# A change to a kernel

A Trainium2 kernel in raw Bass. Each change is traced through the code before it is run; then its result is given, and at the end why.

## The inputs

From the reference program:

~~~python
kernel_name = 'mk_hybrid_d2_jaxref_r8_2926e0'
~~~

The reference program's inputs, by name, type and shape:

~~~text
L0_attn_a_x: float32 [1, 2048, 128]
L0_attn_a_w_qkv: float32 [384, 128]
L0_attn_a_w_out: float32 [128, 128]
L0_attn_a_q_norm_w: float32 [8]
L0_attn_a_k_norm_w: float32 [8]
L0_attn_b_W_qk: float32 [128, 256]
L0_attn_b_b_qk: float32 [256]
L0_attn_b_W_v: float32 [128, 256]
L0_attn_b_b_v: float32 [256]
L0_attn_b_W_g: float32 [128, 256]
L0_attn_b_b_g: float32 [256]
L0_attn_b_W_o: float32 [256, 128]
L0_attn_b_b_o: float32 [128]
L0_ffn_Win: float32 [128, 64]
L0_ffn_bin_: float32 [64]
L0_ffn_W1: float32 [64, 16]
L0_ffn_b1: float32 [64, 16]
L0_ffn_W2: float32 [64, 16]
L0_ffn_b2: float32 [64]
L0_ffn_Wout: float32 [64, 128]
L0_ffn_bout: float32 [128]
L1_attn_a_W_qkv: float32 [384, 128]
L1_attn_a_W_out: float32 [128, 128]
L1_attn_b_time_decay: float32 [128]
L1_attn_b_time_first: float32 [128]
L1_attn_b_time_mix_k: float32 [1, 1, 128]
L1_attn_b_time_mix_v: float32 [1, 1, 128]
L1_attn_b_time_mix_r: float32 [1, 1, 128]
L1_attn_b_Wk: float32 [128, 128]
L1_attn_b_Wv: float32 [128, 128]
L1_attn_b_Wr: float32 [128, 128]
L1_attn_b_Wo: float32 [128, 128]
L1_ffn_ln1_w: float32 [128]
L1_ffn_ln1_b: float32 [128]
L1_ffn_ln2_w: float32 [128]
L1_ffn_ln2_b: float32 [128]
L1_ffn_conv_w: float32 [128, 1, 3]
L1_ffn_attn_w: float32 [128, 384]
L1_ffn_proj_w: float32 [128, 128]
L1_ffn_router_w: float32 [128, 4]
L1_ffn_expert_wv: float32 [4, 128, 1024]
L1_ffn_expert_proj: float32 [4, 512, 128]
~~~

## The kernel

This version passes the check below. Parts that the changes do not touch are left out, as marked.

~~~python
import numpy as np
import concourse.bass as bass
from concourse import mybir
from contextlib import ExitStack
F32 = mybir.dt.float32
BF16 = mybir.dt.bfloat16
ACT = mybir.ActivationFunctionType
ALU = mybir.AluOpType
AX = mybir.AxisListType
T, C, H = 2048, 128, 16
P = 128
NT = T // P
D = C // H
BANK = 512
QC = BANK // P
NQ = T // BANK
NEG = -1e30
PARTS = 3
KROWS = PARTS * PARTS * D
SHIFT = 2
VD = 16
HG = 4
# ... lines 23 to 28 left out
        self.sem, self.sent = sem, 0
    def at(self, n):
        return n + self.sent if self.sent else n
    def done(self, n):
        self.sent += n
class Kernel:
    def __init__(self, nc, ctx):
        self.nc, self.ctx, self.counters, self.count = nc, ctx, {}, 0
    def counter(self, name):
        if name not in self.counters:
            self.counters[name] = Counter(self.ctx.enter_context(self.nc.semaphore(name)))
        return self.counters[name]
    def sb(self, name, shape, dtype=F32, ctx=None):
        self.count += 1
        return (ctx or self.ctx).enter_context(self.nc.sbuf_tensor(f"{name}_{self.count}", shape, dtype))
    def ps(self, name, shape, ctx, dtype=F32):
        self.count += 1
        return ctx.enter_context(self.nc.psum_tensor(f"{name}_{self.count}", shape, dtype))
class Chain:
    def __init__(self, eng, counter):
        self.eng, self.counter, self.n = eng, counter, 0
    def __call__(self, ins):
        self.n += 1
        ins.then_inc(self.counter.sem, 1)
        self.eng.wait_ge(self.counter.sem, self.counter.at(self.n))
# ... lines 54 to 58 left out
def load_k(eng, tile, k_dram, g, parts, cols, sig):
    rows = k_dram.rearrange("(g h d) a t -> g (d a) h t", h=HG, d=D)
    for a in parts:
        eng.dma_start(tile[a * PARTS * D:(a + 1) * PARTS * D, :, cols], rows[g][:, :, cols]).then_inc(sig.sem, 16)
def load_q(eng, tile, q_dram, g, which, cols, sig):
    rows = q_dram.rearrange("(h d) a t -> h a d t", d=D)
    for h, a in which:
        at = slice(a * PARTS * D, (a + 1) * PARTS * D)
        eng.dma_start(tile[at, h, cols], bcast(rows[g * HG + h, a][:, cols], 1, PARTS)).then_inc(sig.sem, 16)
Q_ROWS = [(h, a) for a in range(PARTS) for h in range(HG)]
NROWS = PARTS + len(Q_ROWS)
FIRST_COLS, OTHER_COLS, ALL_COLS = slice(0, BANK), slice(BANK, T), slice(0, T)
# ... lines 71 to 76 stand in the diff
        maskf = k.sb("mask_f32", [P, P], F32, ctx)
        tp = k.ps("weight_t", [P, BANK], ctx)
        loaded, turned, kept = k.counter("loaded"), k.counter("weights_turned"), k.counter("weights_kept")
        plain = [
            (w["X"][:], d["x"].rearrange("o (t p) c -> p (o t) c", p=P)),
            (w["raw"][:, 0:3, :], d["L0_attn_a_w_qkv"].rearrange("(b p) c -> p b c", p=P)),
            (w["raw"][:, 3, :], d["L0_attn_a_w_out"]),
# ... lines 84 to 90 left out
        with nc.Block() as block:
            @block.sync
            def _(sp):
                with nc.allow_non_contiguous_dma(reason="per-channel vectors"):
                    for dst, src in plain:
                        sp.dma_start(dst, src).then_inc(loaded.sem, 16)
                sp.wait_ge(loaded.sem, loaded.at(16 * len(plain)))
            @block.tensor
            def _(pe):
                pe.wait_ge(loaded.sem, loaded.at(16 * len(plain)))
                for b in range(QC):
                    ins = nc.tensor.transpose(tp[:, b * P:(b + 1) * P], w["raw"][:, b, :], w["ident"][:])
                ins.then_inc(turned.sem, 1)
            @block.scalar
            def _(act):
                act.wait_ge(turned.sem, turned.at(1))
                nc.scalar.copy(w["wT"][:, 0:QC, :].rearrange("p a b -> p (a b)"), tp[:]).then_inc(kept.sem, 1)
# ... lines 108 to 116 left out
def rest_loads(d, w):
    plain = [
# ... lines 119 to 143 left out
        (w["decay"][:], d["L1_attn_b_time_decay"].rearrange("(c o) -> c o", o=1)),
# ... lines 145 to 150 left out
        (w["attn_w"][:], d["L1_ffn_attn_w"]),
# ... lines 152 to 156 left out
    for half in range(2):
        at = slice(half * M0, half * M0 + M0)
# ... lines 159 to 167 left out
def layer_norm(k, src, dst, ident, dst_t=None, affine=None, eps=1e-5):
    nc = k.nc
    with ExitStack() as ctx:
# ... lines 171 to 175 left out
        tp = k.ps("ln_t", [P, NQ, BANK], ctx)
        step, var_ready, std_ready, scale_ready = (k.counter("ln_" + n) for n in ("step", "var", "std", "scale"))
        names = ("dve", "act")
        rows, turned, kept = ([k.counter(f"ln_{what}_{n}") for n in names] for what in ("rows", "turned", "kept"))
        half = NQ // 2
        with nc.Block() as block:
            @block.vector
            def _(dve):
# ... lines 184 to 194 left out
                for q in range(half):
# ... lines 196 to 198 left out
                    ins.then_inc(rows[0].sem, 1)
                if dst_t is not None:
                    for q in range(half):
                        dve.wait_ge(turned[0].sem, turned[0].at(q + 1))
                        out = dst_t[:, q * BANK:(q + 1) * BANK]
                        if affine is None:
                            nc.vector.tensor_copy(out, tp[:, q, :]).then_inc(kept[0].sem, 1)
                        else:
                            nc.vector.tensor_scalar(out, tp[:, q, :], affine[0][:, 0:1], affine[1][:, 0:1], ALU.mult, ALU.add).then_inc(kept[0].sem, 1)
            @block.scalar
            def _(act):
# ... lines 210 to 212 left out
                for q in range(half, NQ):
                    for i in range(QC * q, QC * q + QC):
                        ins = nc.scalar.activation(dst[:, i, :], src[:, i, :], ACT.Identity, bias=shift[:, i:i + 1], scale=rstd[:, i:i + 1])
                    ins.then_inc(rows[1].sem, 1)
                if dst_t is not None:
                    for q in range(half, NQ):
                        act.wait_ge(turned[1].sem, turned[1].at(q - half + 1))
                        out = dst_t[:, q * BANK:(q + 1) * BANK]
                        if affine is None:
                            nc.scalar.copy(out, tp[:, q, :]).then_inc(kept[1].sem, 1)
                        else:
                            nc.scalar.activation(out, tp[:, q, :], ACT.Identity, bias=affine[1][:, 0:1], scale=affine[0][:, 0:1]).then_inc(kept[1].sem, 1)
            @block.tensor
            def _(pe):
                if dst_t is not None:
                    for n in range(half):
                        for who in range(2):
                            q = n + who * half
                            pe.wait_ge(rows[who].sem, rows[who].at(n + 1))
                            for i in range(QC):
                                ins = nc.tensor.transpose(tp[:, q, i * P:(i + 1) * P], dst[:, QC * q + i, :], ident[:])
# ... lines 234 to 237 left out
        for who in range(2):
            rows[who].done(half)
# ... lines 240 to 242 left out
def transpose_stage(k, jobs, ident):
    nc = k.nc
    with ExitStack() as ctx:
        tp = k.ps("turn", [P, 4, BANK], ctx)
        turned, kept = k.counter("turned"), k.counter("turn_kept")
        units = [(src, dst, q) for src, dst in jobs for q in range(src.shape[1] // QC)]
        with nc.Block() as block:
            @block.tensor
            def _(pe):
                for n, (src, dst, q) in enumerate(units):
                    if n >= 4:
                        pe.wait_ge(kept.sem, kept.at(n - 3))
                    for i in range(QC):
                        ins = nc.tensor.transpose(tp[:, n % 4, i * P:(i + 1) * P], src[:, QC * q + i, :], ident[:])
                    ins.then_inc(turned.sem, 1)
            @block.scalar
            def _(act):
                for n, (src, dst, q) in enumerate(units):
                    act.wait_ge(turned.sem, turned.at(n + 1))
                    nc.scalar.copy(dst[:, q * BANK:(q + 1) * BANK], tp[:, n % 4, :]).then_inc(kept.sem, 1)
        turned.done(len(units))
        kept.done(len(units))
def output_stage(k, w, pairs, x, turns=()):
    nc = k.nc
    with ExitStack() as ctx:
        src_t = [k.sb(f"turned{n}", [P, T], F32, ctx) for n in range(len(pairs))]
        tp = k.ps("turn", [P, 4, BANK], ctx)
# ... lines 270 to 275 left out
        with nc.Block() as block:
            @block.tensor
            def _(pe):
                def turn(n):
                    if n >= 4:
                        pe.wait_ge(kept.sem, kept.at(n - 3))
                    for i in range(QC):
                        ins = nc.tensor.transpose(tp[:, n % 4, i * P:(i + 1) * P], units[n][0][:, i, :], w["ident"][:])
# ... lines 284 to 302 left out
            def _(act):
                for n, (_, dst) in enumerate(units):
                    act.wait_ge(turned.sem, turned.at(n + 1))
                    nc.scalar.copy(dst, tp[:, n % 4, :]).then_inc(kept.sem, 1)
# ... lines 307 to 315 left out
def project_stage(k, jobs, add_to=False):
    nc = k.nc
    with ExitStack() as ctx:
        out = k.ps("project", [P, 8, BANK], ctx)
        ready, kept = k.counter("projected"), k.counter("project_kept")
        units = [(job, i) for i in range(NT) for job in jobs]
        with nc.Block() as block:
# ... lines 323 to 333 left out
            def _(dve):
                for n, ((chunks, dst, bias), i) in enumerate(units):
                    width = chunks[0][1].shape[-1]
                    dve.wait_ge(ready.sem, ready.at(n + 1))
                    o = out[:, n % 8, 0:width]
                    if add_to:
                        ins = nc.vector.tensor_tensor(dst[:, i, :], o, dst[:, i, :], ALU.add)
                    elif bias is not None:
                        ins = nc.vector.tensor_tensor(dst[:, i, :], o, bias, ALU.add)
                    else:
                        ins = nc.vector.tensor_copy(dst[:, i, :], o)
# ... lines 345 to 351 stand in the diff
    units = [(job, i) for i in range(NT) for job in jobs]
# ... lines 353 to 363 stand in the diff
        loaded = k.counter("loaded")
        projected, evacuated = k.counter("qkv_projected"), k.counter("qkv_evacuated")
        ready = [k.counter(f"qk_ready_{n}") for n in "qk"]
        rounded = [k.counter(f"part_rounded{a}") for a in range(2)]
# ... lines 368 to 375 stand in the diff
            tables = {n: (k.sb(f"cos_{n}", [P, NT, D], F32, ctx), k.sb(f"sin_{n}", [P, NT, D], F32, ctx)) for n in "qk"}
            sq = k.sb("qk_squared", [P, 2, QC, 2 * C], F32, ctx)
            ms = k.sb("qk_mean_square", [P, NQ, QC, 2, H], F32, ctx)
            rms = k.sb("qk_inv_rms", [P, NQ, QC, 2, H], F32, ctx)
            weighted, squared, ms_ready, rms_ready, inverted = (k.counter("qk_" + n) for n in ("tables", "squared", "ms", "rms", "inverted"))
        counts = []
        def tiles(c):
            return slice(QC * c, QC * c + QC)
        def x_of(s, c):
            return qkv[:, tiles(c), s * C:(s + 1) * C]
        def wait_raw(eng, c):
            eng.wait_ge(evacuated.sem, evacuated.at(NU * c + NU))
        def rotate(eng, chain, s, c, tmp):
# ... lines 389 to 391 left out
            eng.tensor_tensor(ws[:, :, :, 0:half], xs[:, :, :, half:], bcast(sin[:, :, 0:half], 2, H), ALU.mult)
            chain(eng.tensor_tensor(ws[:, :, :, half:], xs[:, :, :, 0:half], bcast(sin[:, :, half:], 2, H), ALU.mult))
            chain(eng.tensor_tensor(xs, xs, bcast(cos, 2, H), ALU.mult))
            return eng.tensor_tensor(x_of(s, c), x_of(s, c), tmp, ALU.add)
        def make_ready(eng, chain, s, c, tmp):
            if mode == "decay":
                xs = x_of(s, c).rearrange("p t (h d) -> p t h d", d=D)
                table = w["qdecay" if s == 0 else "kdecay"][:, tiles(c), :]
                last = eng.tensor_tensor(xs, xs, bcast(table, 3, D), ALU.mult)
            else:
                if c > 0:
                    eng.wait_ge(ready[s].sem, ready[s].at(c))
                last = rotate(eng, chain, s, c, tmp)
            if norm:
# ... lines 406 to 408 left out
        def normalise(eng, s, c):
            xs = x_of(s, c).rearrange("p t (h d) -> p t h d", d=D)
            eng.tensor_tensor(xs, xs, bcast(rms[:, c, :, s, :], 3, D), ALU.mult).then_inc(ready[s].sem, 1)
        with nc.Block() as block:
            @block.tensor
            def _(pe):
# ... lines 415 to 424 left out
                def turn(c):
                    for a in range(PARTS):
                        if c > 0:
                            pe.wait_ge(copied[a].sem, copied[a].at(c))
                        for s in range(2):
# ... lines 430 to 433 left out
                            for i in range(QC):
                                ins = nc.tensor.transpose(tp[a][:, s, i * P:(i + 1) * P], parts[:, c % 2, s, a, i, :], w["ident16"][:])
                        ins.then_inc(turned[a].sem, 1)
                for n in range(NQ + 2):
                    if n < NQ:
                        project(n)
                    if n >= 2:
# ... lines 441 to 447 stand in the diff
                    c = n - 1
                    if 0 <= c < NQ:
                        for s in range(2):
                            act.wait_ge(ready[s].sem, ready[s].at(c + 1))
                            if c >= 2:
                                act.wait_ge(turned[0].sem, turned[0].at(c - 1))
                            nc.scalar.copy(parts[:, c % 2, s, 0], x_of(s, c)).then_inc(rounded[0].sem, 1)
                    if n < NQ and not biased:
                        for u in range(NU * n, NU * n + NU):
                            (_, dst, _), i = units[u]
                            act.wait_ge(projected.sem, projected.at(u + 1))
                            nc.scalar.copy(dst[:, i, :], out[u % BANKS][:, 0:dst.shape[-1]]).then_inc(evacuated.sem, 1)
                    if n < NQ and norm:
# ... lines 461 to 463 left out
                        nc.scalar.activation(sq[:, n % 2], qkv[:, tiles(n), 0:2 * C], ACT.Square).then_inc(squared.sem, 1)
                    if 0 <= c < NQ:
                        for s in range(2):
# ... lines 467 to 469 left out
                            nc.scalar.copy(parts[:, c % 2, s, 1], rest[:, c % 2, s]).then_inc(rounded[1].sem, 1)
                    if n < NQ and norm:
                        act.wait_ge(ms_ready.sem, ms_ready.at(n + 1))
                        nc.scalar.sqrt(rms[:, n], ms[:, n]).then_inc(rms_ready.sem, 1)
                    if n >= 2:
                        for a in act_copies:
                            copy_out(act, nc.scalar.copy, a, n - 2)
            def cut_rest(eng, ops, s, c):
                if 0 <= c < NQ:
                    eng.wait_ge(rounded[0].sem, rounded[0].at(2 * c + s + 1))
                    ops.tensor_tensor(rest[:, c % 2, s], x_of(s, c), parts[:, c % 2, s, 0], ALU.subtract).then_inc(left[s].sem, 1)
            def cut_last(eng, ops, s, c):
                if 0 <= c < NQ:
                    eng.wait_ge(rounded[1].sem, rounded[1].at(2 * c + s + 1))
                    if c >= 2:
                        eng.wait_ge(turned[2].sem, turned[2].at(c - 1))
                    ops.tensor_tensor(parts[:, c % 2, s, 2], rest[:, c % 2, s], parts[:, c % 2, s, 1], ALU.subtract).then_inc(left[s].sem, 1)
            @block.vector
            def _(dve):
                chain = Chain(dve, step_v)
                if norm:
# ... lines 491 to 495 left out
                for n in range(NQ + 2):
                    cut_rest(dve, nc.vector, 0, n - 1)
                    if n < NQ:
# ... lines 499 to 503 left out
                        if norm:
# ... lines 505 to 511 left out
                    if n < NQ and norm:
# ... lines 513 to 516 left out
                    if n >= 2:
                        for a in range(PARTS):
# ... lines 519 to 522 left out
            def _(pool):
                chain = Chain(pool, step_p)
                if norm:
                    pool.wait_ge(weighted.sem, weighted.at(1))
                for n in range(NQ + 1):
                    cut_rest(pool, nc.gpsimd, 1, n - 1)
                    if n < NQ:
                        wait_raw(pool, n)
                        if norm:
# ... lines 532 to 534 left out
                    if n < NQ and norm:
# ... lines 536 to 539 left out
            def _(sp):
                if rows:
                    pad_rows(sp, w, *rows, padded)
                with nc.allow_non_contiguous_dma(reason="per-channel vectors"):
                    for dst, src in loads:
                        sp.dma_start(dst, src).then_inc(loaded.sem, 16)
                for c in range(NQ):
                    for a in range(PARTS):
# ... lines 548 to 560 stand in the diff
        projected.done(len(units))
        evacuated.done(len(units))
        for a in range(2):
            ready[a].done(NQ)
            rounded[a].done(2 * NQ)
            left[a].done(2 * NQ)
# ... lines 567 to 574 stand in the diff
            weighted.done(1)
            for sig in (squared, ms_ready, rms_ready, inverted):
                sig.done(NQ)
UNITS = [(g, j if g % 2 == 0 else NQ - 1 - j) for g in range(NG) for j in range(NQ)]
LOAD_STEPS = 10
def attention_plan():
    steps = [(u, kt) for u, (_, j) in enumerate(UNITS) for kt in range(QC * (j + 1))]
# ... lines 582 to 595 left out
    ring, at = [], 0
# ... lines 597 to 615 left out
def attention_stage(k, w, v, parts_dram, first_rows, scale, y):
# ... lines 617 to 622 left out
    with ExitStack() as ctx:
# ... lines 624 to 629 left out
        mxt = k.sb("row_max_turned", [SHIFT * HG * QC, 2, P], BF16, ctx)
        ot = k.sb("out_turned", [P, BANK], F32, ctx)
        masked = k.sb("masked_scores", [P, 2, BANK], F32, ctx)
        rden = k.sb("inv_denominator", [P, 2, QC, HG], F32, ctx)
        ring = [k.ps(f"stat{n}", [P, BANK], ctx) for n in range(RBANKS)]
        sc = [k.ps(f"score{n}", [P, 2, BANK], ctx) for n in range(2)]
        acc = k.ps("pv", [P, BANK], ctx)
# ... lines 637 to 642 stand in the diff
        max_step, max_ready = k.counter("max_step"), k.counter("row_max_ready")
        scored, expd, pv_done = k.counter("scores_ready"), k.counter("probs_ready"), k.counter("pv_done")
        out_copied, cut = k.counter("pv_copied_out"), k.counter("probs_masked")
        v_cleared, v_ready, acc_cleared = k.counter("v_cleared"), k.counter("v_ready"), k.counter("acc_cleared")
        NL = NROWS * 16
        NPOOL = 5 * 16
        OWN = [n for n, item in enumerate(RING) if item[2] == "max" and item[4][2] == UNITS[item[3]][1]]
# ... lines 650 to 655 left out
        with nc.Block() as block:
            @block.sync
            def _(sp):
                def load_group(g):
                    if g >= GBUFS:
                        sp.wait_ge(scored.sem, scored.at(2 * LAST[(g - GBUFS + 1) * NQ - 1] + 2))
                        sp.dma_start(uq[g % GBUFS][KROWS:ROWS].rearrange("r h t -> r (h t)"), w["pad"][0].partition_broadcast(SHIFT)).then_inc(cleared[g % GBUFS].sem, 16)
                    load_k(sp, uk[g % GBUFS], parts_dram[1], g, range(PARTS), ALL_COLS, loaded[g % GBUFS])
                    load_q(sp, uq[g % GBUFS], parts_dram[0], g, Q_ROWS, ALL_COLS, loaded[g % GBUFS])
                def load_shift(u):
                    at = [n for n, item in enumerate(RING) if item[2] == "shift" and item[3] == u][0]
                    g, j = UNITS[u]
                    sp.wait_ge(stat_used.sem, stat_used.at(at + 1))
# ... lines 669 to 674 stand in the diff
                pad_rows(sp, w, uq[1], uk[1], padded[1])
                load_group(1)
                todo = [(item[0], 1, item[3]) for item in RING if item[2] == "shift" and item[3] > 0]
                todo += [(LAST[(g - GBUFS + 1) * NQ - 1] + 1, 0, g) for g in range(GBUFS, NG)]
                for _, is_shift, what in sorted(todo):
                    if is_shift:
                        load_shift(what)
                    else:
                        load_group(what)
# ... lines 684 to 689 stand in the diff
                        pool.wait_ge(expd.sem, expd.at(2 * t + hp + 1))
                        tile = probs[:, (2 * t + hp) % PSLOTS, :, 0:P]
# ... lines 692 to 697 stand in the diff
                def copy_out(u):
                    act.wait_ge(pv_done.sem, pv_done.at(LAST[u] + 1))
                    if u >= 1:
                        at = [n for n, item in enumerate(RING) if item[2] == "out" and item[3] == u - 1][0]
                        act.wait_ge(stat_full.sem, stat_full.at(at + 1))
                    nc.scalar.copy(ot[:], acc[:]).then_inc(out_copied.sem, 1)
                for t in range(NS):
# ... lines 705 to 715 left out
            def _(pe):
# ... lines 717 to 725 left out
                def shift_unit(n, u):
                    rows = SHIFT * HG * QC
                    nc.tensor.transpose(ring[n % RBANKS][0:rows, 0:P // 2].bitcast(BF16), mxb[:, u % 2, :], w["ident16"][:]).then_inc(stat_full.sem, 1)
# ... lines 729 to 732 left out
                def fill_ring(t, half):
                    for n, (at, which, kind, u, arg) in enumerate(RING):
                        if (at, which) != (t, half):
                            continue
                        if kind == "max" and arg == (0, 0, 0):
                            g = UNITS[u][0]
                            if u == 0:
                                pe.wait_ge(begun.sem, begun.at(NL))
# ... lines 741 to 804 left out
            def _(dve):
# ... lines 806 to 833 left out
                def shift_unit(n, u):
                    if u >= 2:
                        dve.wait_ge(shift_in[u % 2].sem, shift_in[u % 2].at(HG * 16 * (u // 2)))
                    rows = mxt.shape[0]
                    nc.vector.tensor_copy(mxt[:, u % 2, :], ring[n % RBANKS][0:rows, 0:P // 2].bitcast(BF16)).then_inc(stat_used.sem, 1)
# ... lines 839 to 853 left out
        begun.done(NL)
        by_pool.done(NPOOL)
        for sig in padded:
            sig.done(2 * 16)
# ... lines 858 to 861 left out
        for sig in shift_in:
            sig.done(HG * 16 * NU // 2)
# ... lines 864 to 872 left out
        for sig in (v_cleared, v_ready, acc_cleared):
            sig.done(1)
def spline_ffn_stage(k, w, xn_t, x):
    nc = k.nc
    HALF = T // 2
    with ExitStack() as ctx:
# ... lines 879 to 885 left out
        with nc.Block() as block:
            @block.tensor
            def _(pe):
                for c in range(2):
                    for half in range(2):
                        ins = nc.tensor.matmul(sp_in[half * M0:half * M0 + M0, c, :], w["Win"][:],
                                               xn_t[:, half * HALF + c * BANK:half * HALF + (c + 1) * BANK], start=True, stop=True,
# ... lines 893 to 895 left out
                for q in range(NQ):
                    half = q // 2
                    at = slice(half * M0, half * M0 + M0)
# ... lines 899 to 941 left out
def chunk_stage(k, w, kk, v, q_t, k_t, width, keep, out, inner=True):
# ... lines 943 to 947 left out
    with ExitStack() as ctx:
# ... lines 949 to 967 left out
        with nc.Block() as block:
# ... lines 969 to 990 left out
            def _(pe):
                def scores(i, slot, first=False):
# ... lines 993 to 996 left out
                    if inner:
# ... lines 998 to 1000 left out
                        for b in range(NB):
                            rows = slice(b * QC * D, (b + 1) * QC * D)
                            nc.tensor.matmul(st_ps[b][:], kts[rows, slot, :], qx[rows, slot, :, :].rearrange("p j t -> p (j t)"),
# ... lines 1004 to 1015 left out
                def finish(i, slot, first_two=False):
# ... lines 1017 to 1020 left out
                    if inner:
                        pe.wait_ge(pv_copied.sem, pv_copied.at(i + 1))
                        rows = w["ident"][:].rearrange("p (g e) -> p g e", e=32)[:, :, 0:width]
                        for j in range(H // QC):
                            ins = nc.tensor.matmul(o[:, j * QC * width:(j + 1) * QC * width].rearrange("p (g e) -> p g e", e=width),
                                                   ot[:, j * P:(j + 1) * P], rows, start=False, stop=j == H // QC - 1)
# ... lines 1027 to 1076 left out
            def _(act):
# ... lines 1078 to 1082 left out
                def copy_pv(i, first=False):
# ... lines 1084 to 1086 left out
                    nc.scalar.copy(ot[:], pv_ps[:]).then_inc(pv_copied.sem, 1)
                def take_out(i, par):
                    act.wait_ge(o_ready.sem, o_ready.at(i + 1))
                    nc.scalar.copy(out[:, bass.ds(i, 1), :], o_ps[par][:, 0:VW]).then_inc(o_used.sem, 1)
# ... lines 1091 to 1093 left out
                def stage_v(i, slot):
                    nc.scalar.copy(vs[:, slot, :, 0:width], v[:, bass.ds(i, 1), :].rearrange("p o (h e) -> p (o h) e", e=width)).then_inc(staged_v.sem, 1)
# ... lines 1096 to 1129 left out
def linear_features_stage(k, w, qkv, v9):
    nc = k.nc
    with ExitStack() as ctx:
# ... lines 1133 to 1137 left out
        with nc.Block() as block:
            @block.vector
            def _(dve):
                chain = Chain(dve, step)
                for n in range(2):
                    nc.vector.tensor_scalar(low[:, :, n * C:(n + 1) * C], qkv[:, :, n * C:(n + 1) * C], 0.0, None, ALU.min).then_inc(clipped.sem, 1)
                for n in range(2):
                    dve.wait_ge(exped.sem, exped.at(n + 1))
                    part = qkv[:, :, n * C:(n + 1) * C]
                    chain(nc.vector.scalar_tensor_tensor(part, part, 0.0, low[:, :, n * C:(n + 1) * C], ALU.max, ALU.add))
                chain(nc.vector.tensor_scalar(qkv[:, :, 0:C], qkv[:, :, 0:C], float(D) ** -0.5, None, ALU.mult))
                counts.append(chain.n)
            @block.scalar
            def _(act):
# ... lines 1152 to 1156 left out
                for i in range(SHARE, NT):
                    ins = nc.scalar.copy(v9[:, i, :].rearrange("p (h e) -> p h e", e=D + 1)[:, :, 0:D],
                                         qkv[:, i, 2 * C:3 * C].rearrange("p (h d) -> p h d", d=D))
                ins.then_inc(v_act.sem, 1)
            @block.gpsimd
            def _(pool):
                nc.gpsimd.memset(v9[:], 1.0).then_inc(v_step.sem, 1)
                pool.wait_ge(v_step.sem, v_step.at(1))
                for i in range(SHARE):
                    ins = nc.gpsimd.tensor_copy(v9[:, i, :].rearrange("p (h e) -> p h e", e=D + 1)[:, :, 0:D],
                                                qkv[:, i, 2 * C:3 * C].rearrange("p (h d) -> p h d", d=D))
# ... lines 1168 to 1189 left out
def retention_heads_stage(k, w, v, parts_dram, part, diag, ret):
# ... lines 1191 to 1195 left out
        at = 0 if i < 5 else LONG
# ... lines 1197 to 1204 left out
    with ExitStack() as ctx:
# ... lines 1206 to 1210 left out
        ot = k.sb("own_out_turned", [P, BANK], F32, ctx)
        a_ps = [k.ps(f"abs_act_ps{n}", [P, LONG], ctx) for n in range(2)]
        d_ps = [k.ps(f"abs_dve_ps{n}", [P, BANK], ctx) for n in range(DRING)]
        o_ps = k.ps("own_out_ps", [P, BANK], ctx)
        loaded = [k.counter(f"ret_rows_loaded{n}") for n in range(2)]
        a_full, a_used, d_full, d_used = (k.counter("abs_" + n) for n in ("act_full", "act_used", "dve_full", "dve_used"))
        v_ready, abs_ready = k.counter("ret_v_ready"), k.counter("own_abs_ready")
# ... lines 1218 to 1223 stand in the diff
        order = []
        for n in range(NV):
            order += [("a", m) for m in range(n * NA // NV, (n + 1) * NA // NV)]
            order.append(("d", n))
        PV_AT, TURN_AT, READ_AT = 8, 14, 16
        COPY_AT = (PV_AT + NQ) * NA // NV
        with nc.Block() as block:
            @block.sync
            def _(sp):
                def body(h, par, first=False):
                    if not first:
                        sp.wait_ge(a_full.sem, a_full.at(h * NA - NA))
                        sp.wait_ge(d_full.sem, d_full.at(h * NV - NV))
                    for a in range(PARTS):
                        if first and a == PARTS - 1:
                            sp.wait_ge(q_padded.sem, q_padded.at(par + 1))
                            sp.wait_ge(k_padded.sem, k_padded.at(par + 1))
# ... lines 1241 to 1246 stand in the diff
                    for par in range(2):
                        body(2 * n + par, par)
            @block.gpsimd
            def _(pool):
                for par in range(2):
                    nc.gpsimd.memset(km[PADDED, par, :], 0.0).then_inc(k_padded.sem, 1)
                    pool.wait_ge(k_padded.sem, k_padded.at(par + 1))
# ... lines 1254 to 1276 left out
            def _(pe):
                def own_out(h, par, piece, first=False):
# ... lines 1279 to 1283 left out
                    for i in range(piece * QC, piece * QC + QC):
                        j, g, at = i // QC, i % QC, slice(i * P, (i + 1) * P)
# ... lines 1286 to 1335 left out
            def _(act):
                act.wait_ge(cleared.sem, cleared.at(1))
                def copy_out(h):
# ... lines 1339 to 1341 left out
                    nc.scalar.copy(ot[:], o_ps[:]).then_inc(o_copied.sem, 1)
# ... lines 1343 to 1445 left out
def rwkv_stage(k, w, xn_t, out_t):
    nc = k.nc
    with ExitStack() as ctx:
# ... lines 1449 to 1466 left out
        with nc.Block() as block:
            @block.vector
            def _(dve):
                chain = Chain(dve, step)
                chain(nc.vector.tensor_scalar(om[:], w["mix"][:], -1.0, 1.0, ALU.mult, ALU.add))
                for n in range(3):
                    dve.wait_ge(scaled.sem, scaled.at(n + 1))
                    nc.vector.scalar_tensor_tensor(xm[:, n, 1:], xn_t[:, 0:T - 1], om[:, n:n + 1], xm[:, n, 1:],
# ... lines 1475 to 1513 left out
            def _(pe):
                for n in range(3):
                    pe.wait_ge(mixed.sem, mixed.at(n + 1))
                    for q in range(NQ):
# ... lines 1518 to 1520 left out
                        nc.tensor.matmul(ps[:, u % 4, :], w["wT"][:, 8 + n, :], xm[:, n, q * BANK:(q + 1) * BANK],
                                         start=True, stop=True).then_inc(fed.sem, 1)
            @block.scalar
            def _(act):
                nc.scalar.activation(wneg[:], w["decay"][:], ACT.Exp).then_inc(w_ready.sem, 1)
                for n in range(3):
                    nc.scalar.activation(xm[:, n, :], xn_t[:], ACT.Copy, scale=w["mix"][:, n:n + 1]).then_inc(scaled.sem, 1)
# ... lines 1528 to 1530 left out
                nc.scalar.activation(wt[:], xn_t[:], ACT.Identity, bias=wneg[:, 0:1], scale=0.0).then_inc(w_ready.sem, 1)
                for u in range(3 * NQ):
                    act.wait_ge(fed.sem, fed.at(u + 1))
                    dst = kvr[:, u // NQ, (u % NQ) * BANK:(u % NQ + 1) * BANK]
                    if u < 2 * NQ:
                        nc.scalar.copy(dst, ps[:, u % 4, :]).then_inc(kept.sem, 1)
# ... lines 1537 to 1553 left out
        for sig in (max_ready, den_ready, num_ready, add_ready):
            sig.done(1)
        exps.done(4)
def conv_stage(k, w, h_t, hc_t):
# ... lines 1558 to 1560 left out
    with nc.Block() as block:
        @block.vector
        def _(dve):
            chain = Chain(dve, step)
            chain(nc.vector.tensor_scalar(hc_t[:], h_t[:], w["conv_w"][:, 2:3], None, ALU.mult))
            for tap in (1, 0):
                lag = 2 - tap
                chain(nc.vector.scalar_tensor_tensor(hc_t[:, lag:], h_t[:, 0:T - lag], w["conv_w"][:, tap:tap + 1], hc_t[:, lag:], ALU.mult, ALU.add))
# ... lines 1569 to 1677 left out
def store_stage(k, x, out):
    nc = k.nc
    stored = k.counter("stored")
    with nc.Block() as block:
        @block.sync
        def _(sp):
            sp.dma_start(out.rearrange("o (t p) c -> p (o t) c", p=P), x[:]).then_inc(stored.sem, 16)
            sp.wait_ge(stored.sem, stored.at(16))
# ... lines 1686 to 1691 stand in the diff
    output_stage(k, w, [(y, wo)], x, turns)
def spline_layer(k, w, x):
    with ExitStack() as ctx:
        xn = k.sb("xn", [P, NT, C], F32, ctx)
        xn_t = k.sb("xn_t", [P, T], F32, ctx)
        layer_norm(k, x, xn, w["ident"], xn_t)
        spline_ffn_stage(k, w, xn_t, x)
def retention_layer(k, w, x, parts_dram):
# ... lines 1700 to 1711 stand in the diff
        with ExitStack() as inner:
            q_t = k.sb("ret_q_t", [P, T], F32, inner)
            transpose_stage(k, [(qkv[:, :, 0:C], q_t)], w["ident"])
            chunk_stage(k, w, qkv[:, :, C:2 * C], qkv[:, :, 2 * C:], q_t, None, VD, w["bd16"][:], ret, inner=False)
        retention_heads_stage(k, w, qkv[:, :, 2 * C:], parts_dram, part, diag, ret)
        retention_norm_stage(k, w, part, diag, ret, gate, x)
        output_stage(k, w, [(gate[:, :, b * C:(b + 1) * C], w["w_o_r"][:, b, :]) for b in range(2)], x)
def linear_layer(k, w, x):
    with ExitStack() as ctx:
        xn_t = k.sb("xn_t", [P, T], F32, ctx)
        with ExitStack() as inner:
            xn = k.sb("xn", [P, NT, C], F32, inner)
            layer_norm(k, x, xn, w["ident"], xn_t)
        with ExitStack() as inner:
            qkv = k.sb("lin_qkv", [P, NT, 3 * C], F32, inner)
            v9 = k.sb("v9", [P, NT, H * (D + 1)], F32, inner)
            project_stage(k, [([(xn_t, w["wT"][:, 4:7, :].rearrange("p b c -> p (b c)"))], qkv, None)])
            linear_features_stage(k, w, qkv, v9)
            q_t = xn_t
            k_t = k.sb("lin_k_t", [P, T], F32, inner)
            transpose_stage(k, [(qkv[:, :, 0:C], q_t), (qkv[:, :, C:2 * C], k_t)], w["ident"])
            chunk_stage(k, w, qkv[:, :, C:2 * C], v9, q_t, k_t, D + 1, w["bd9"][:], v9)
            linear_divide_stage(k, v9, qkv[:, :, 0:C])
            output_stage(k, w, [(qkv[:, :, 0:C], w["wT"][:, 7, :])], x)
def rwkv_layer(k, w, x):
    with ExitStack() as ctx:
        xn_t = k.sb("xn_t", [P, T], F32, ctx)
        out_t = k.sb("rwkv_t", [P, T], F32, ctx)
        with ExitStack() as inner:
            xn = k.sb("xn", [P, NT, C], F32, inner)
            layer_norm(k, x, xn, w["ident"], xn_t)
        rwkv_stage(k, w, xn_t, out_t)
        project_stage(k, [([(out_t, w["wT"][:, 11, :])], x, None)], add_to=True)
def conv_moe_layer(k, w, x, parts_dram):
    nc = k.nc
    with ExitStack() as ctx:
        y = k.sb("moe_y", [P, NT, C], F32, ctx)
# ... lines 1749 to 1755 stand in the diff
                    h = k.sb("ln1", [P, NT, C], F32, norm)
# ... lines 1757 to 1763 stand in the diff
            h_t = k.sb("ln2_t", [P, T], F32, inner)
            layer_norm(k, y, h, w["ident"], h_t, affine=(w["ln2_w"], w["ln2_b"]))
            experts_stage(k, w, h_t, y, x)
def build(nc, d, out):
    ctx = ExitStack()
    with ctx:
        k = Kernel(nc, ctx)
        w = {name: k.sb(name, shape, dtype) for name, shape, dtype in [
            ("X", [P, NT, C], F32), ("wT", [P, 12, C], F32), ("ident", [P, P], F32), ("ident16", [P, P], BF16),
# ... lines 1773 to 1780 left out
            ("mix", [P, 3], F32), ("decay", [P, 1], F32), ("first", [P, 1], F32),
            ("ln1_w", [P, 1], F32), ("ln1_b", [P, 1], F32), ("ln2_w", [P, 1], F32), ("ln2_b", [P, 1], F32),
            ("conv_w", [P, 3], F32), ("attn_w", [P, 3 * C], F32), ("proj_w", [P, C], F32), ("router", [P, E], F32),
            ("expert_wv", [P, E, 2 * DFF], F32), ("expert_proj", [P, E, DFF // P, C], F32)]}
        parts_dram = [nc.dram_tensor(f"{n}_parts", (C, PARTS, T), BF16, kind="Internal").ap() for n in "qk"]
        x = w["X"]
        w["pad"] = d["c_pad"].bitcast(BF16)
# ... lines 1788 to 1800 stand in the diff
        retention_layer(k, w, x, parts_dram)
        spline_layer(k, w, x)
        linear_layer(k, w, x)
        conv_moe_layer(k, w, x, parts_dram)
        rwkv_layer(k, w, x)
        conv_moe_layer(k, w, x, parts_dram)
        store_stage(k, x, out)
# ... lines 1808 to 1849 left out
~~~

## The check

Each version is built for the chip and then run in the instruction-level simulator with its race detector on. The run must end, and the outputs must be finite and agree with the reference within bounds. A version can fail by a data race, a semaphore race, a deadlock, NaN or inf, wrong values, a read of memory that it has not written, or a refusal by the build. The simulator fills memory that was never written with NaN and refuses most reads of bytes that still belong to an earlier tile.

## Change 1, to the kernel above

~~~diff
--- before.py
+++ after.py
@@ -71,6 +71,11 @@
 def pad_rows(eng, w, q_tile, k_tile, sig):
     for n, tile in enumerate((q_tile, k_tile)):
         eng.dma_start(tile[KROWS:P].rearrange("r h t -> r (h t)"), w["pad"][n].partition_broadcast(P - KROWS)).then_inc(sig.sem, 16)
+def parts_stored(k):
+    return [k.counter(f"parts_stored{c}") for c in range(NQ)]
+def wait_parts(eng, stored):
+    for sig in stored:
+        eng.wait_ge(sig.sem, sig.at(0))
 def load_stage(k, d, w):
     nc = k.nc
     with ExitStack() as ctx:
@@ -345,7 +350,7 @@
                     ins.then_inc(kept.sem, 1)
         ready.done(len(units))
         kept.done(len(units))
-def qkv_stage(k, w, jobs, qkv, parts_dram, mode, loads=(), rows=None):
+def qkv_stage(k, w, jobs, qkv, parts_dram, mode, turned_sb, loads=(), rows=None):
     nc = k.nc
     half = D // 2
     BANKS = 4
@@ -353,11 +358,11 @@
     NU = len(jobs) * QC
     norm = mode == "norm"
     biased = jobs[0][2] is not None
+    ROWS_AFTER = [slice(0, 3), slice(3, 7), slice(7, 9), slice(9, len(Q_ROWS))]
     act_copies = (0, 1, 2) if mode == "decay" else (0, 2)
     with ExitStack() as ctx:
         parts = k.sb("parts", [P, 2, 2, PARTS, QC, C], BF16, ctx)
         rest = k.sb("parts_rest", [P, 2, 2, QC, C], F32, ctx)
-        turned_sb = k.sb("parts_t", [P, 2, PARTS, T], BF16, ctx)
         work = k.sb("rope_work", [P, 2, QC, C], F32, ctx)
         out = [k.ps(f"project{n}", [P, BANK], ctx) for n in range(BANKS)]
         tp = [k.ps(f"parts_turn{a}", [P, 2, BANK], ctx, BF16) for a in range(PARTS)]
@@ -368,8 +373,8 @@
         left = [k.counter(f"part_left_{n}") for n in "qk"]
         turned = [k.counter(f"part_turned{a}") for a in range(PARTS)]
         copied = [k.counter(f"part_copied{a}") for a in range(PARTS)]
-        stored, step_v, step_p = k.counter("parts_stored"), k.counter("qk_step_dve"), k.counter("qk_step_pool")
-        stored_first = k.counter("first_parts_stored")
+        step_v, step_p = k.counter("qk_step_dve"), k.counter("qk_step_pool")
+        stored = parts_stored(k)
         begun, padded = k.counter("first_block_loaded"), k.counter("rows_padded0")
         tables = {n: (w["cos"], w["sin"]) for n in "qk"}
         if norm:
@@ -441,7 +446,9 @@
                         turn(n - 2)
             def copy_out(eng, copy, a, c):
                 eng.wait_ge(turned[a].sem, turned[a].at(c + 1))
-                copy(turned_sb[:, :, a, c * BANK:(c + 1) * BANK], tp[a][:]).then_inc(copied[a].sem, 1)
+                if c >= 2:
+                    eng.wait_ge(stored[c - 2].sem, stored[c - 2].at(2 * 16))
+                copy(turned_sb[:, c % 2, :, a, :], tp[a][:]).then_inc(copied[a].sem, 1)
             @block.scalar
             def _(act):
                 for n in range(NQ + 2):
@@ -548,13 +555,12 @@
                         sp.wait_ge(copied[a].sem, copied[a].at(c + 1))
                     cols = slice(c * BANK, (c + 1) * BANK)
                     for s in range(2):
-                        sp.dma_start(parts_dram[s][:, :, cols], turned_sb[:, s, :, cols]).then_inc((stored if c else stored_first).sem, 16)
-                    if c == 0:
-                        sp.wait_ge(stored_first.sem, stored_first.at(16 * 2))
-                        if rows:
-                            load_k(sp, rows[1], parts_dram[1], 0, range(PARTS), cols, begun)
-                            load_q(sp, rows[0], parts_dram[0], 0, Q_ROWS, cols, begun)
-                sp.wait_ge(stored.sem, stored.at(16 * 2 * (NQ - 1)))
+                        sp.dma_start(parts_dram[s][:, :, cols], turned_sb[:, c % 2, s]).then_inc(stored[c].sem, 16)
+                    if rows:
+                        if c == 0:
+                            sp.wait_ge(stored[0].sem, stored[0].at(2 * 16))
+                            load_k(sp, rows[1], parts_dram[1], 0, range(PARTS), FIRST_COLS, begun)
+                        load_q(sp, rows[0], parts_dram[0], 0, Q_ROWS[ROWS_AFTER[c]], FIRST_COLS, begun)
                 if loads:
                     sp.wait_ge(loaded.sem, loaded.at(16 * len(loads)))
         loaded.done(16 * len(loads))
@@ -567,8 +573,8 @@
         for a in range(PARTS):
             turned[a].done(NQ)
             copied[a].done(NQ)
-        stored_first.done(16 * 2)
-        stored.done(16 * 2 * (NQ - 1))
+        for sig in stored:
+            sig.done(2 * 16)
         step_v.done(counts[0])
         step_p.done(counts[1])
         if norm:
@@ -637,6 +643,7 @@
         loaded, begun = [k.counter(f"group_loaded{b}") for b in range(GBUFS)], k.counter("first_block_loaded")
         cleared = [k.counter(f"shift_rows_cleared{b}") for b in range(GBUFS)]
         by_pool = k.counter("rows_loaded_by_pool")
+        stored = parts_stored(k)
         padded = [k.counter(f"rows_padded{b}") for b in range(GBUFS)]
         shift_in = [k.counter(f"shift_rows_loaded{n}") for n in range(2)]
         stat_full, stat_used = k.counter("stat_bank_full"), k.counter("stat_bank_used")
@@ -669,6 +676,7 @@
                     for h in range(HG):
                         rows = uq[g % GBUFS][KROWS:ROWS, h, j * BANK:(j + 1) * BANK].rearrange("n (i q) -> n i q", q=P)
                         sp.dma_start(rows, mxt[h * SHIFT * QC:(h + 1) * SHIFT * QC, u % 2, :]).then_inc(shift_in[u % 2].sem, 16)
+                wait_parts(sp, stored)
                 load_k(sp, uk[0], parts_dram[1], 0, range(PARTS), OTHER_COLS, loaded[0])
                 load_q(sp, uq[0], parts_dram[0], 0, Q_ROWS[0:2], OTHER_COLS, loaded[0])
                 load_shift(0)
@@ -684,6 +692,7 @@
             @block.gpsimd
             def _(pool):
                 nc.gpsimd.memset(v9[:], 1.0).then_inc(v_cleared.sem, 1)
+                wait_parts(pool, stored)
                 load_q(pool, uq[0], parts_dram[0], 0, Q_ROWS[7:], OTHER_COLS, by_pool)
                 for n, t in enumerate(DIAG):
                     for hp in range(2):
@@ -692,6 +701,7 @@
                         nc.gpsimd.affine_select(tile, tile, [[0, 2], [1, P]], ALU.is_ge, 0.0, base=0, channel_multiplier=-1).then_inc(cut.sem, 1)
             @block.scalar
             def _(act):
+                wait_parts(act, stored)
                 load_q(act, uq[0], parts_dram[0], 0, Q_ROWS[2:7], OTHER_COLS, loaded[0])
                 act.wait_ge(v_cleared.sem, v_cleared.at(1))
                 nc.scalar.copy(v9[:, :, :, 0:D], v[:, :, 2 * C:3 * C].rearrange("p t (h d) -> p t h d", d=D)).then_inc(v_ready.sem, 1)
@@ -1218,6 +1228,7 @@
         o_ready, o_used, cleared = k.counter("own_out_ready"), k.counter("own_out_used"), k.counter("abs_cleared")
         o_copied, o_turned = k.counter("own_out_copied"), k.counter("own_out_turned")
         q_padded, k_padded = k.counter("ret_q_padded"), k.counter("ret_k_padded")
+        stored = parts_stored(k)
         PADDED = slice(64, P)
         NL = 2 * PARTS * 16
         q_rows, k_rows = (parts_dram[s].rearrange("(h d) a t -> h a d t", d=D) for s in range(2))
@@ -1241,6 +1252,7 @@
                         at = slice(a * PARTS * D, (a + 1) * PARTS * D)
                         sp.dma_start(qm[at, par, :], bcast(q_rows[h, a], 0, PARTS)).then_inc(loaded[par].sem, 16)
                         sp.dma_start(km[at, par, :], k_rows[h]).then_inc(loaded[par].sem, 16)
+                wait_parts(sp, stored)
                 body(0, 0, first=True)
                 body(1, 1, first=True)
                 with sp.Fori(1, H // 2) as n:
@@ -1686,6 +1698,8 @@
     stored.done(16)
 def first_group_rows(k, ctx):
     return [k.sb(f"first_group_{what}", [P, HG, T], BF16, ctx) for what in "qk"]
+def turned_parts(k, ctx):
+    return k.sb("parts_t", [P, 2, 2, PARTS, BANK], BF16, ctx)
 def softmax_layer(k, w, qkv, wo, parts_dram, rows, x, turns=()):
     y = qkv[:, :, 0:C]
     attention_stage(k, w, qkv, parts_dram, rows, float(D) ** -0.5, y)
@@ -1700,12 +1714,13 @@
     with ExitStack() as ctx:
         qkv = k.sb("ret_qkv", [P, NT, BANK], F32, ctx)
         gate = k.sb("ret_gate", [P, NT, H * VD], F32, ctx)
+        parts_t = turned_parts(k, ctx)
         with ExitStack() as inner:
             xn = k.sb("xn", [P, NT, C], F32, inner)
             xn_t = k.sb("xn_t", [P, T], F32, inner)
             layer_norm(k, x, xn, w["ident"], xn_t)
             jobs = [([(xn_t, w["w_qkv_r"][:])], qkv, w["b_qkv_r"][:]), ([(xn_t, w["w_g"][:])], gate, w["b_g"][:])]
-            qkv_stage(k, w, jobs, qkv, parts_dram, "decay")
+            qkv_stage(k, w, jobs, qkv, parts_dram, "decay", parts_t)
         part = k.sb("abs_part", [P, H, NT, 3], F32, ctx)
         diag = k.sb("abs_diag", [P, H, NT], F32, ctx)
         ret = k.sb("ret_out", [P, NT, H * VD], F32, ctx)
@@ -1749,7 +1764,7 @@
         layer_norm(k, x, y, w["ident"])
         with ExitStack() as inner:
             qkv = k.sb("qkv", [P, NT, 3 * C], F32, inner)
-            rows = first_group_rows(k, inner)
+            rows, parts_t = first_group_rows(k, inner), turned_parts(k, inner)
             with ExitStack() as first:
                 hc_t = k.sb("conv_t", [P, T], F32, first)
                 with ExitStack() as norm:
@@ -1757,7 +1772,7 @@
                     h_t = k.sb("ln1_t", [P, T], F32, norm)
                     layer_norm(k, y, h, w["ident"], h_t, affine=(w["ln1_w"], w["ln1_b"]))
                     conv_stage(k, w, h_t, hc_t)
-                qkv_stage(k, w, [([(hc_t, w["attn_w"][:])], qkv, None)], qkv, parts_dram, "rope", rows=rows)
+                qkv_stage(k, w, [([(hc_t, w["attn_w"][:])], qkv, None)], qkv, parts_dram, "rope", parts_t, rows=rows)
             softmax_layer(k, w, qkv, w["proj_w"][:], parts_dram, rows, y)
         with ExitStack() as inner:
             h = k.sb("ln2", [P, NT, C], F32, inner)
@@ -1788,13 +1803,13 @@
         with ExitStack() as inner:
             w["raw"] = k.sb("raw_weights", [P, 12, C], F32, inner)
             qkv = k.sb("qkv", [P, NT, 3 * C], F32, inner)
-            rows = first_group_rows(k, inner)
+            rows, parts_t = first_group_rows(k, inner), turned_parts(k, inner)
             with ExitStack() as first:
                 xn = k.sb("xn", [P, NT, C], F32, first)
                 xn_t = k.sb("xn_t", [P, T], F32, first)
                 load_stage(k, d, w)
                 layer_norm(k, x, xn, w["ident"], xn_t)
-                qkv_stage(k, w, [([(xn_t, w["wT"][:, 0:3, :].rearrange("p b c -> p (b c)"))], qkv, None)], qkv, parts_dram, "norm", rest_loads(d, w), rows)
+                qkv_stage(k, w, [([(xn_t, w["wT"][:, 0:3, :].rearrange("p b c -> p (b c)"))], qkv, None)], qkv, parts_dram, "norm", parts_t, rest_loads(d, w), rows)
             turns = [(w["raw"][:, b:b + QC, :], w["wT"][:, b:b + QC, :].rearrange("p a b -> p (a b)")) for b in (QC, 2 * QC)]
             softmax_layer(k, w, qkv, w["wT"][:, 3, :], parts_dram, rows, x, turns)
         spline_layer(k, w, x)
~~~

### Trace

1. Hunks in order.
 - New `parts_stored` (NQ counters `parts_stored0..3`) and `wait_parts`, which waits each for `sig.at(0)`.
 - `qkv_stage`: takes `turned_sb` as an argument, adds `ROWS_AFTER`, drops its own `[P, 2, PARTS, T]` tile.
 - `stored` becomes a list; `stored_first` goes.
 - `copy_out`: gains a wait from `c >= 2` and writes slot `c % 2`.
 - SP loop: stores from slot `c % 2`, increments `stored[c]`, spreads the q loads over four trips, loses the final wait.
 - `done` accounting per counter.
 - `attention_stage`: `wait_parts` on SP, Pool and Activation.
 - `retention_heads_stage`: `wait_parts` on SP.
 - `turned_parts` tile `[P, 2, 2, PARTS, BANK]` in the three callers.

2. Shapes and partitions. `turned_sb[:, c % 2, :, a, :]` is [128, 2, 512], the same as `tp[a]` = [P, 2, BANK] BF16. `turned_sb[:, c % 2, s]` is [128, 3, 512], matching `parts_dram[s][:, :, cols]` with T cut to 512. The copy is still Scalar or Vector from PSUM to SBUF, and the partition dim stays first. All legal.

3. Does the two-slot buffer get overwritten while a store still reads it? c = 0 writes slot 0, c = 1 slot 1, without waits. c = 2 writes slot 0 after `eng.wait_ge(stored[0].sem, stored[0].at(32))`; c = 3 writes slot 1 after `stored[1]`. Each counter takes exactly two DMAs of 16, s = 0 and s = 1, so 32 means that both have landed in full. The Trainium skill's DMA page says that only the full 16 shows that a DMA's data has landed, and that two DMAs sharing a semaphore can mislead a partial wait; here every wait is for the complete sum. The wait is inside `copy_out`, so each engine calling it carries it. Vector's call is in left-out lines; any call through `copy_out` has the wait. The slots are safe.

4. Is the store reading finished data? SP waits `copied[a].at(c + 1)` for all three a before trip c, as before, and those increments sit on the copies. Yes.

5. Can the new wait close a cycle? Activation at n = 4 (c = 2) needs `stored[0]`. SP posts it after `copied[0..2]` reach 1, which Activation and Vector do in their n = 2 trip, two iterations earlier. SP's only wait in between is `stored[0].at(32)` on its own issued DMAs; load issues wait on nothing. At n = 5, `stored[1]` needs copies of c = 1, done at n = 3. Vector waiting at n = 4 for `stored[0]` needs Activation's n = 2 copies, which depend on work of earlier trips. PE's `turn(c)` needs `copied[a].at(c)`, again earlier. In "decay" mode Activation copies all three and SP has no `rows`, so the argument is simpler. No cycle.

6. First-block loads. `Q_ROWS` has PARTS·HG = 12 entries; the slices are 3 + 4 + 2 + 3 = 12 without overlap. With three `load_k` DMAs that makes 15 = NROWS, so `begun` climbs 240, equal to `NL = NROWS * 16`, and PE waits `begun.at(NL)`. Trips 1 to 3 read `parts_dram[0]` columns 0–511, whose stores SP waited for at c = 0 through `stored[0]`; later stores write columns 512 and up. `FIRST_COLS` is slice(0, 512), the earlier `cols` at c = 0. Destination rows are 0–71; `pad_rows` writes 72–127. Nothing collides.

7. The removed wait: `sp.wait_ge(stored.sem, ...)` covered c = 1..3 before the stage ended. Who now relies on it? First, DRAM readers in attention: SP reads OTHER_COLS after `wait_parts(sp, stored)`, and `load_group(1)` comes later on SP; Pool's `load_q` and Activation's `load_q` each follow their own `wait_parts`. Retention's printed reads are in SP's `body`, whose first calls follow `wait_parts(sp, stored)`; the loop is behind it in SP order.

8. Value of those waits: `done` adds 32 after each `qkv_stage`, so `at(0)` is 32 in layer 0, then 64 in retention, 96 and 128 in the two MoE layers. `at` returns n + sent when sent is nonzero. Each wait is therefore for everything issued so far, not zero, since every reader stage is built after its `qkv_stage`.

9. Second dependent of the removed wait: the source buffer must live until the stores end. `parts_t` is entered in `inner` (build and MoE) or `ctx` (retention), outside the scopes freed after `qkv_stage`. In build and MoE it is released after `softmax_layer`, where three engines wait. In retention it lasts until the layer's end, with SP's wait in `retention_heads_stage` before that. The buffers freed at stage end (`parts`, `rest`, `work` and, in "norm" mode, the tables, `sq`, `ms` and `rms`) are not DMA sources.

10. Third: DRAM rewritten by the next layer, and the counter raised again. SP issues the next stores only after its own `wait_parts` of the former layer, so no write-after-write and no increment of two generations mixing. The old reads of `parts_dram` end by waits that the diff leaves (`begun` is awaited by PE; others partly left out).

11. Do the stages between qkv and retention_heads touch the pending stores? `transpose_stage` and `chunk_stage` use `qkv`, `q_t` and new tiles, all allocated while `parts_t` is held. No overlap.

12. Space. The tile shrinks from 24576 B to 2·2·3·512·2 = 12288 B, so qkv stages fall by 12 KiB, while attention and the later retention stages grow by 12 KiB. The passing layer-0 qkv stage held about 16 KiB of xn/xn_t, 12 parts, 8 rest, 24 turned, 4 work, 8 `sq` and some 6 of tables: 78 KiB over raw, qkv and rows. Attention swaps these for a second 32 KiB group and smaller tiles; `PSLOTS` and others are left out, so the total cannot be formed. The retention heads hold 80 KiB of outer tiles against roughly 140 KiB in that old layer-0 peak. A refusal is possible but unsupported.

13. Semaphores: four names replace two, so two more; the full count is not printed. No name collides with `store_stage`'s "stored".

14. Weighing: the riskiest new access is the cross-stage store of blocks 1 to 3 against attention's reads, closed by `wait_parts` on each of the three issuing engines; slot reuse is closed by `stored[c - 2].at(2 * 16)`. No fault found; the remaining doubt is unseen space. The forecast is a pass.

Verdict before the run: it passes the check (chance of passing: 88 in 100).

### Result

The version passed the check. It also gave the right result on a Trainium2 chip.

## Why change 1 passed

A near version failed with a data race:

~~~text
RaceCondition: Single-core race (core 0)
WRITE(v_ones_78) without proper synchronization with prior op READ(parts_t_59) that updates parts_stored to 32, but this WRITE only waited on parts_stored >= 0. The prior op is SDMA packets on HWDGE queue of SP (qSPDynamicHW) engines 0,1,2,3,4,5,6,7,8,9,10,11,12,13,14,15 (#78 on engine 0).
Prior Instruction I-715 :  SP DMACopy out=[dt.bfloat16@k_parts_set+512:[[2048, 384], [1, 1], [1, 512]]] in=[dt.bfloat16@parts_t_59_set+6656:[[12288, 128], [2048, 3], [1, 512]]] queue=qSPDynamicHW mode=Copy oob_is_err=True cce_op=AluOpType.bypass single_packet=False ant_dge_precooked=False  update:S[parts_stored]+=16
[cut]
~~~

From that version to this one (the hunks that bear on the fault; 9 others are left out):

~~~diff
--- before.py
+++ after.py
@@ -346,5 +351,5 @@
         ready.done(len(units))
         kept.done(len(units))
-def qkv_stage(k, w, jobs, qkv, parts_dram, mode, loads=(), rows=None):
+def qkv_stage(k, w, jobs, qkv, parts_dram, mode, turned_sb, loads=(), rows=None):
     nc = k.nc
     half = D // 2
@@ -354,9 +359,9 @@
     norm = mode == "norm"
     biased = jobs[0][2] is not None
+    ROWS_AFTER = [slice(0, 3), slice(3, 7), slice(7, 9), slice(9, len(Q_ROWS))]
     act_copies = (0, 1, 2) if mode == "decay" else (0, 2)
     with ExitStack() as ctx:
         parts = k.sb("parts", [P, 2, 2, PARTS, QC, C], BF16, ctx)
         rest = k.sb("parts_rest", [P, 2, 2, QC, C], F32, ctx)
-        turned_sb = k.sb("parts_t", [P, 2, PARTS, T], BF16, ctx)
         work = k.sb("rope_work", [P, 2, QC, C], F32, ctx)
         out = [k.ps(f"project{n}", [P, BANK], ctx) for n in range(BANKS)]
@@ -549,10 +556,10 @@
                     cols = slice(c * BANK, (c + 1) * BANK)
                     for s in range(2):
-                        sp.dma_start(parts_dram[s][:, :, cols], turned_sb[:, s, :, cols]).then_inc((stored if c else stored_first).sem, 16)
-                    if c == 0:
-                        sp.wait_ge(stored_first.sem, stored_first.at(16 * 2))
-                        if rows:
-                            load_k(sp, rows[1], parts_dram[1], 0, range(PARTS), cols, begun)
-                            load_q(sp, rows[0], parts_dram[0], 0, Q_ROWS, cols, begun)
+                        sp.dma_start(parts_dram[s][:, :, cols], turned_sb[:, c % 2, s]).then_inc(stored[c].sem, 16)
+                    if rows:
+                        if c == 0:
+                            sp.wait_ge(stored[0].sem, stored[0].at(2 * 16))
+                            load_k(sp, rows[1], parts_dram[1], 0, range(PARTS), FIRST_COLS, begun)
+                        load_q(sp, rows[0], parts_dram[0], 0, Q_ROWS[ROWS_AFTER[c]], FIRST_COLS, begun)
                 if loads:
                     sp.wait_ge(loaded.sem, loaded.at(16 * len(loads)))
@@ -686,5 +693,5 @@
             def _(pool):
                 nc.gpsimd.memset(v9[:], 1.0).then_inc(v_cleared.sem, 1)
-                pool.wait_ge(stored.sem, stored.at(0))
+                wait_parts(pool, stored)
                 load_q(pool, uq[0], parts_dram[0], 0, Q_ROWS[7:], OTHER_COLS, by_pool)
                 for n, t in enumerate(DIAG):
@@ -1692,4 +1699,6 @@
 def first_group_rows(k, ctx):
     return [k.sb(f"first_group_{what}", [P, HG, T], BF16, ctx) for what in "qk"]
+def turned_parts(k, ctx):
+    return k.sb("parts_t", [P, 2, 2, PARTS, BANK], BF16, ctx)
 def softmax_layer(k, w, qkv, wo, parts_dram, rows, x, turns=()):
     y = qkv[:, :, 0:C]
@@ -1706,4 +1715,5 @@
         qkv = k.sb("ret_qkv", [P, NT, BANK], F32, ctx)
         gate = k.sb("ret_gate", [P, NT, H * VD], F32, ctx)
+        parts_t = turned_parts(k, ctx)
         with ExitStack() as inner:
             xn = k.sb("xn", [P, NT, C], F32, inner)
@@ -1711,5 +1721,5 @@
             layer_norm(k, x, xn, w["ident"], xn_t)
             jobs = [([(xn_t, w["w_qkv_r"][:])], qkv, w["b_qkv_r"][:]), ([(xn_t, w["w_g"][:])], gate, w["b_g"][:])]
-            qkv_stage(k, w, jobs, qkv, parts_dram, "decay")
+            qkv_stage(k, w, jobs, qkv, parts_dram, "decay", parts_t)
         part = k.sb("abs_part", [P, H, NT, 3], F32, ctx)
         diag = k.sb("abs_diag", [P, H, NT], F32, ctx)
@@ -1755,5 +1765,5 @@
         with ExitStack() as inner:
             qkv = k.sb("qkv", [P, NT, 3 * C], F32, inner)
-            rows = first_group_rows(k, inner)
+            rows, parts_t = first_group_rows(k, inner), turned_parts(k, inner)
             with ExitStack() as first:
                 hc_t = k.sb("conv_t", [P, T], F32, first)
@@ -1763,5 +1773,5 @@
                     layer_norm(k, y, h, w["ident"], h_t, affine=(w["ln1_w"], w["ln1_b"]))
                     conv_stage(k, w, h_t, hc_t)
-                qkv_stage(k, w, [([(hc_t, w["attn_w"][:])], qkv, None)], qkv, parts_dram, "rope", rows=rows)
+                qkv_stage(k, w, [([(hc_t, w["attn_w"][:])], qkv, None)], qkv, parts_dram, "rope", parts_t, rows=rows)
             softmax_layer(k, w, qkv, w["proj_w"][:], parts_dram, rows, y)
         with ExitStack() as inner:
@@ -1794,5 +1804,5 @@
             w["raw"] = k.sb("raw_weights", [P, 12, C], F32, inner)
             qkv = k.sb("qkv", [P, NT, 3 * C], F32, inner)
-            rows = first_group_rows(k, inner)
+            rows, parts_t = first_group_rows(k, inner), turned_parts(k, inner)
             with ExitStack() as first:
                 xn = k.sb("xn", [P, NT, C], F32, first)
@@ -1800,5 +1810,5 @@
                 load_stage(k, d, w)
                 layer_norm(k, x, xn, w["ident"], xn_t)
-                qkv_stage(k, w, [([(xn_t, w["wT"][:, 0:3, :].rearrange("p b c -> p (b c)"))], qkv, None)], qkv, parts_dram, "norm", rest_loads(d, w), rows)
+                qkv_stage(k, w, [([(xn_t, w["wT"][:, 0:3, :].rearrange("p b c -> p (b c)"))], qkv, None)], qkv, parts_dram, "norm", parts_t, rest_loads(d, w), rows)
             turns = [(w["raw"][:, b:b + QC, :], w["wT"][:, b:b + QC, :].rearrange("p a b -> p (a b)")) for b in (QC, 2 * QC)]
             softmax_layer(k, w, qkv, w["wT"][:, 3, :], parts_dram, rows, x, turns)
~~~

The change drops SP's wait for the stores of blocks 1 to 3 at the end of `qkv_stage`, so those of blocks 2 and 3 may still be reading `parts_t` when the next stage starts (block 1's are awaited in `copy_out` at c = 3). The weak spot is therefore the life of that tile. It now comes from `turned_parts(k, inner)` in the callers (from `turned_parts(k, ctx)` in `retention_layer`), so its bytes stay taken through `softmax_layer` or the retention heads, where `wait_parts` collects the stores. Slot reuse inside the stage is closed by `stored[c - 2].at(2 * 16)`.

The near version still had `turned_sb = k.sb("parts_t", [P, 2, PARTS, T], BF16, ctx)` in the stage's own scope, freed at its end. The message names a WRITE to `v_ones_78` against a store's READ of `parts_t_59`: input offset 6656 = 3 · 2048 + 512, so c = 1, s = 1. The write is likely `nc.gpsimd.memset(v9[:], 1.0)`, which stands before Pool's wait; the line allocating v9 is not printed. That order is unchanged here and harmless, since v9 can no longer receive those bytes.

The rule comes from the message and the code: a compute instruction's write to the bytes of a DMA's source, reallocated or not, must be ordered after the DMA's read of them, here by a wait on its semaphore. The Trainium skill's DMA page adds that only the full increment shows that data has landed.

The trace in hindsight. The forecast was right. Step 9 decided it: the source must live until the stores end, and the callers' scopes hold it. That is the near version's fault. Step 14 ranks the DRAM reads as riskiest, but Pool's wait, the one printed, also stands in the near version; the tile's scope made the difference. One phrase is too wide: step 14 counts block 1 among the cross-stage stores, but `copy_out` at c = 3 waits for `stored[1]`, so only the stores of blocks 2 and 3 can outlive the stage. Recounted: 3 + 4 + 2 + 3 = 12 rows, 15 · 16 = 240, 24576 and 12288 B, 78, 80 and 140 KiB all hold. Step 12 rested partly on a guess, since `GBUFS` and the `uq` and `uk` tiles are not printed; step 3 for Vector's copies, and step 10 in part, rested on left-out lines. The pass settles the open doubts over space and semaphore count.

To carry over. When a stage's closing wait on DMA stores moves into a later stage, check that the stores' source tile stays allocated until that wait, and look at writes that the later stage issues ahead of it.
